# A change to a kernel

A Trainium2 kernel in Tile. Each change is traced through the code before it is run; then its result is given, and at the end why.

## The inputs

From the reference program:

~~~python
kernel_name = 'mk_xattn_ffn_d2_seqx_r4_1a9d7b'
~~~

The reference program's inputs, by name, type and shape:

~~~text
x: float32 [4, 512, 512]
ctx_1024: float32 [4, 512, 256]
L0_xattn_in_proj_w: float32 [512, 256]
L0_xattn_conv_w: float32 [512, 4]
L0_xattn_conv_b: float32 [512]
L0_xattn_x_proj_w: float32 [48, 512]
L0_xattn_dt_proj_w: float32 [512, 16]
L0_xattn_dt_proj_b: float32 [512]
L0_xattn_A_log: float32 [512, 16]
L0_xattn_D: float32 [512]
L0_ffn_gate_weight: float32 [64, 512]
L0_ffn_gate_up_proj: float32 [64, 384, 512]
L0_ffn_down_proj: float32 [64, 512, 192]
L0_ffn_similarity: float32 [64, 64]
L1_xattn_Wq: float32 [512, 2048]
L1_xattn_Wk: float32 [256, 2048]
L1_xattn_Wv: float32 [256, 2048]
L1_xattn_Wo: float32 [2048, 512]
L1_xattn_gq: float32 [128]
L1_xattn_gk: float32 [128]
L1_ffn_w1: float32 [2048, 512]
L1_ffn_w2: float32 [512, 2048]
~~~

## The kernel

This version passes the check below. Parts that the changes do not touch are left out, as marked.

~~~python
from contextlib import ExitStack
import concourse.bass as bass
import concourse.tile as tile
from concourse import mybir
from concourse._compat import with_exitstack
from concourse.masks import make_identity
F32 = mybir.dt.float32
F16 = mybir.dt.float16
BF16 = mybir.dt.bfloat16
F8 = mybir.dt.float8e4
I16 = mybir.dt.int16
I32 = mybir.dt.int32
# ... lines 13 to 16 left out
PSUM = bass.MemoryType.PSUM
DRAM = bass.MemoryType.DRAM
P = 128
B, S, DM = 4, 512, 512
NT = B * S // P
NC = DM // P
CTX = 256
# ... lines 24 to 26 left out
E, TOPK, SEL, FI = 64, 8, 4, 192
THRESH = 0.5
FL = FI - P
ROOMS = ((352, 2), (328, 4), (312, 8), (300, 12), (292, 16), (284, 24), (276, 30), (268, 36),
         (264, 40), (256, 46), (248, 54), (240, 58), (232, E))
THREE = 40
FIRST = 3
LESS = [(m - less, end) for (m, end), less in zip(ROOMS, [m for m, _ in ROOMS[1:]] + [0])]
ROOM = [next(m for m, end in ROOMS if i < end) for i in range(E)]
BASE = [2 * i + min(i, THREE) for i in range(E + 1)]
ROWS = [sum(ROOM[:i]) for i in range(E + 1)]
NB = BASE[E]
# ... lines 39 to 45 stand in the diff
class Common:
    def __init__(self, tc, pool):
        nc = tc.nc
        self.tc, self.nc, self.pool = tc, nc, pool
        self.ident = pool.tile([P, P], F32, name="ident")
        make_identity(nc, self.ident)
        self.ones = pool.tile([P, P], F32, name="ones")
        nc.vector.memset(self.ones, 1.0)
        self.half = pool.tile([P, 1], F32, name="mhalf")
        nc.vector.memset(self.half, -0.5)
    def gains(self, w):
        nc, pool = self.nc, self.pool
        g = pool.tile([HD, 2], F32, name="gains")
        nc.gpsimd.dma_start(g[:, 0:1], w["gq"])
        nc.gpsimd.dma_start(g[:, 1:2], w["gk"])
        self.gkq = pool.tile([HD, 1], F32, name="gkq")
        nc.gpsimd.tensor_tensor(self.gkq, g[:, 0:1], g[:, 1:2], ALU.mult)
        nc.gpsimd.tensor_scalar(self.gkq, self.gkq, HD ** -0.5, None, ALU.mult)
def rsqrt(nc, pool, out, v, tag):
    shape = list(out.shape)
    r = pool.tile(shape, F32, name=f"rs_r_{tag}", tag=f"rs_r_{tag}")
    t = pool.tile(shape, F32, name=f"rs_t_{tag}", tag=f"rs_t_{tag}")
# ... lines 68 to 73 left out
def layernorm_stats(nc, pool, xs, tag):
    n = len(xs)
    mv = pool.tile([P, n, 2], F32, name=f"mv_{tag}", tag=f"mv_{tag}")
    for i, x in enumerate(xs):
        st = pool.tile([P, 6], F32, name=f"st_{tag}", tag=f"st_{tag}")
# ... lines 79 to 85 left out
class Plan:
    def __init__(self):
        self.steps, self.count, self.now = [], 0, 0
    def at(self, time, f, *a):
        self.steps.append((time, self.count, f, a))
        self.count += 1
    def run(self):
        while self.steps:
            step = min(self.steps, key=lambda x: x[:2])
            self.steps.remove(step)
            self.now, _, f, a = step
            f(*a)
class Stats:
    def __init__(self, cm, x_all, pool, work):
        self.cm, self.x_all, self.work = cm, x_all, work
        self.all = [pool.tile([P, 2, 4], F32, name=f"s_all{i}") for i in range(NT // 2)]
        self.rstd, self.nmr = ([t[:, :, k] for t in self.all] for k in (2, 3))
    def pair(self, i):
        nc = self.cm.nc
        mv, rstd, nmr = self.all[i], self.rstd[i], self.nmr[i]
        for t in range(2):
            st = self.work.tile([P, 6], F32, name="s_st")
            nc.vector.bn_stats(st, self.x_all[:, 2 * i + t, :])
# ... lines 109 to 114 left out
class Gate:
    W = E + SEL
    def __init__(self, cm, x_all, w, dr, const, work, rows, turned, psum, stats):
        self.cm, self.x_all, self.dr, self.stats = cm, x_all, dr, stats
        self.work, self.rows, self.turned, self.psum = work, rows, turned, psum
# ... lines 120 to 125 left out
    def norm(self, t):
        nc = self.nc
        n, i = divmod(t, 2)
        xn = self.s[t] = self.rows.tile([P, DM], F32, name="g_xn")
        nc.scalar.activation(xn, self.x_all[:, t, :], AF.Identity,
# ... lines 131 to 138 left out
    def take(self, t):
        if t % 2 == 0:
            self.s["xT"] = self.work.tile([P, NC, 2, P], F32, name="g_xT")
        self.nc.scalar.copy(self.s["xT"][:, :, t % 2, :], self.s.pop(t))
# ... lines 143 to 177 left out
def ssm_phase(ctx, cm, x_all, w, kv, router_stats):
    tc, nc = cm.tc, cm.nc
    pool = {n: ctx.enter_context(tc.tile_pool(name=f"a_p{n}", bufs=n)) for n in (1, 2, 3, 4, 5)}
    cp = ctx.enter_context(tc.tile_pool(name="a_const", bufs=1))
    small = ctx.enter_context(tc.tile_pool(name="a_small", bufs=2))
    dp = ctx.enter_context(tc.tile_pool(name="a_dram", bufs=1, space=DRAM))
    ps = ctx.enter_context(tc.tile_pool(name="a_ps", bufs=1, space=PSUM))
    py = ctx.enter_context(tc.tile_pool(name="a_py", bufs=1, space=PSUM))
    pda = ctx.enter_context(tc.tile_pool(name="a_pda", bufs=2, space=PSUM))
    KC = CTX // P
    NP = DS // 2
    SL = NC * NP
    R = 64
    def load_x(b):
        nc.sync.dma_start(x_all[:, b * NC:(b + 1) * NC, :],
                          w["x"][b * S:(b + 1) * S, :].rearrange("(c p) d -> p c d", p=P))
    st = {}
    def load_ctx(b, again=False):
        t = pool[2].tile([P, KC, S], F32, name="ctxb")
        nc.sync.dma_start(t, w["ctxT"][:, b * S:(b + 1) * S].rearrange("(k p) s -> p k s", p=P))
        if again:
            st[b]["ctx"] = t
            return
        st[b] = dict(ctx=t, u=[], gz=[], delta=[], du=[], bb=[], cb=[],
                     mv=small.tile([P, NC, 2], F32, name="mv"))
    winT = cp.tile([P, KC, DM], F32, name="winT")
    nc.sync.dma_start(winT, w["in_proj_wT"].rearrange("(k p) e -> p k e", p=P))
# ... lines 205 to 210 stand in the diff
        nc.scalar.dma_start(t, w[n])
    negA = cp.tile([P, NC, DS], F32, name="negA")
    nc.scalar.dma_start(negA, w["A_log"].rearrange("(c p) n -> p c n", p=P))
    xpT = cp.tile([P, NC, R], F32, name="xpT")
    nc.vector.memset(xpT[:, :, DR:R // 2], 0.0)
    for at, rows_ in ((slice(0, DR), slice(0, DR)), (slice(R // 2, R), slice(DR, DR + 2 * DS))):
        nc.scalar.dma_start(xpT[:, :, at],
                            w["x_proj_wT"][:, rows_].rearrange("(c p) k -> p c k", p=P))
# ... lines 219 to 227 left out
    bc_dram = dp.tile([B, R // 2, S], F32, name="bc_dram")
# ... lines 229 to 233 left out
    def project_in(b, c):
        s = st[b]
        s["pin"] = ps.tile([P, S], F32, name="pin")
        for k in range(KC):
            nc.tensor.matmul(s["pin"], winT[:, k, c * P:(c + 1) * P], s["ctx"][:, k, :],
                             start=k == 0, stop=k == KC - 1)
    def take_in(b):
        t = st[b]["xin"] = pool[2].tile([P, S + DC - 1], F32, name="xin", tag="dA")
        nc.vector.memset(t[:, 0:DC - 1], 0.0)
        nc.scalar.copy(t[:, DC - 1:], st[b]["pin"])
    def conv(b, c, j):
        s = st[b]
        if j == 0:
            s["pin"] = ps.tile([P, S], F32, name="pc", tag="pin")
        nc.tensor.matmul(s["pin"], taps[:, c, j, :], s["xin"][:, j:j + S], start=j == 0, stop=j == DC - 1)
    def take_conv(b, c):
        u = pool[5].tile([P, S], F32, name="u")
        nc.scalar.activation(u, st[b]["pin"], AF.Identity, bias=vecs["conv_b"][:, c:c + 1])
        st[b]["u"].append(u)
    def conv_0(c):
        s = st[0]
        pin = s["pin", c] = (py if c == 1 else ps).tile([P, S], F32, name="pin0",
                                                        tag=("pa", "yT", "pin", "pv")[c])
        for k in range(KC):
            nc.tensor.matmul(pin, winT[:, k, c * P:(c + 1) * P], s["ctx"][:, k, :],
                             start=k == 0, stop=k == KC - 1)
    def take_conv_0(c):
# ... lines 261 to 263 left out
        pin = s.pop(("pin", c))
        nc.scalar.copy(t[:, DC - 1:], pin)
        u = pool[5].tile([P, S], F32, name="u")
        nc.scalar.activation(u, pin, AF.Identity, bias=vecs["conv_b"][:, c:c + 1],
                             scale=vecs["conv_w"][:, c, DC - 1:])
        s["u"].append(u)
# ... lines 270 to 282 left out
    def stats(b, c):
        sts = small.tile([P, 6], F32, name="st_a")
        nc.vector.bn_stats(sts, x_all[:, b * NC + c, :])
# ... lines 286 to 295 left out
    def silu_gz(b):
        s = st[b]
        for c in range(NC):
            gz = pool[4].tile([P, S], F32, name="gz")
            nc.scalar.activation(gz, x_all[:, b * NC + c, :], AF.Silu, bias=s["nmr"][:, c:c + 1],
                                 scale=s["rstd"][:, c:c + 1])
            s["gz"].append(gz)
        tables(nc)
    def project(b):
        pd = st[b]["pd"] = ps.tile([R, S], F32, name="pd", tag="pa")
# ... lines 306 to 311 left out
    def rows(b, g):
        for name, row in (("bb", g * NG), ("cb", DS + g * NG)):
# ... lines 314 to 316 left out
            st[b][name].append(t)
    def dt(b, c):
        pdt = st[b]["pdt"] = ps.tile([P, S], F32, name="pdt", tag="pa")
        nc.tensor.matmul(pdt, dtT[:, c * P:(c + 1) * P], st[b]["xd"][0:DR + 1, :], start=True,
                         stop=True)
    def steps_a(b):
# ... lines 323 to 325 left out
        s["relu"] = pool[2].tile([P, S], F32, name="delta")
# ... lines 327 to 330 left out
        s = st[b]
        nc.scalar.activation(s["pdt"], s["e"], AF.Identity, bias=cm.ones[:, 0:1])
        s["ln"] = pool[1].tile([P, S], F32, name="ln", tag="yg")
        nc.scalar.activation(s["ln"], s["pdt"], AF.Ln)
    def steps_b(b):
        s = st[b]
        t, delta = s.pop("pdt"), s.pop("relu")
        nc.vector.scalar_tensor_tensor(t, t, 1.0, s["e"], ALU.subtract, ALU.subtract)
# ... lines 339 to 351 stand in the diff
    def load_wv(n):
        g = n // (S // P) % (H // HG)
        cols = slice(g * HG * HD, (g + 1) * HG * HD)
        wvs[n // (S // P)] = t = pool[2].tile([P, KC, HG * HD], F32, name="Wv")
        nc.sync.dma_start(t, w["Wv"][:, cols].rearrange("(k p) e -> p k e", p=P))
    def values(b, n, Wv):
        g, kc = divmod(n, S // P)
        pv = pvs[b, n] = ps.tile([P, HG * HD], F32, name="pv")
        at = slice(kc * P, (kc + 1) * P)
        for k in range(KC):
            nc.tensor.matmul(pv, st[b]["ctx"][:, k, at], Wv[:, k, :], start=k == 0,
                             stop=k == KC - 1)
    def take_values(b, n):
        g, kc = divmod(n, S // P)
        v = pool[2].tile([P, HG * HD], F32, name="v")
        nc.scalar.copy(v, pvs.pop((b, n)))
# ... lines 368 to 379 stand in the diff
            b, c, i = seq[q]
            dAs[q] = (pool[2].tile([P, 2, S], F32, name="dA") if early else
                      pda.tile([P, 2, S], F32, name="dA"))
            for j in range(2):
                n = 2 * i + j
                nc.scalar.activation(dAs[q][:, j, :], st[b]["delta"][c], AF.Exp,
                                     scale=negA[:, c, n:n + 1])
    def scan(q):
# ... lines 388 to 391 left out
        dA, dBu = dAs.pop(q), dBus.pop(q)
# ... lines 393 to 397 left out
    def turn_onto(yT, t, first, last):
        for lc in range(NC):
            nc.tensor.matmul(yT[:, lc, :], t[:, lc * P:(lc + 1) * P], cm.ident,
                             is_transpose=True, start=first and lc == 0, stop=last,
                             skip_group_check=True)
    def sums(q):
# ... lines 404 to 406 left out
        if i == 0:
            yTs[b, c] = py.tile([P, NC, P], F32, name="yT")
# ... lines 409 to 416 left out
    def gate(b, c):
        s = st[b]
        pg = ps.tile([P, NC, P], F32, name="pgz", tag="pa")
# ... lines 420 to 426 left out
    def result(b, c):
        t = pool[1].tile([P, NC, P], F32, name="yg")
        nc.vector.tensor_tensor(t, yTs.pop((b, c)), st[b]["gzT"], ALU.mult)
        xv = x_all[:, b * NC:(b + 1) * NC, c * P:(c + 1) * P]
        nc.gpsimd.tensor_tensor(xv, xv, t, ALU.add)
    def ahead(b, s):
# ... lines 433 to 436 left out
        if s == 20 and b + 1 < B:
            load_ctx(b + 1)
        if s == 20 and b + 1 == B:
# ... lines 440 to 448 left out
        if s in (26, 28, 30):
            rows(b, (s - 26) // 2)
    def ahead_ends(b, s):
        if s in (22, 28):
            decays((b - 1) * SL + s + 2, early=True)
# ... lines 454 to 464 left out
    keys = Keys(cm, w, kv, cm.k_small, lambda n: pool[1].tile([P, S], F32, name=f"k_{n}"),
                lambda shape, name: ps.tile(shape, F32, name=name, tag=banks[name]),
                lambda b: (st[b]["ctx"], 0))
    key_plan = {}
    def key_at(q, ends, f, *a):
        key_plan.setdefault((q, ends), []).append((f, a))
    def key_task(b, h, bank):
        banks.update(pk=bank, kpss="pv")
        keys.task(b, h)
    def plan_key(q, b, h, bank):
        key_at(q, True, key_task, b, h, bank)
        key_at(q + 2, False, keys.evict)
        key_at(q + 2, True, keys.squares)
        key_at(q + 3, False, keys.take)
    for b in range(B - 1):
        for j, (s, bank) in enumerate(((14, "pa"), (22, "pin"), (24, "pin"), (26, "pin"), (30, "pin"))):
# ... lines 481 to 489 stand in the diff
            f(*a)
    for c in range(NC):
        conv_0(c)
    for c in range(NC):
        take_conv_0(c)
        taps_0(c)
        make_taps(c)
        if c > 1:
            silu_0(c - 2)
    silu_0(2)
    silu_0(3)
    project(0)
    take_project(0)
    rows(0, 0)
    for c in range(NC):
# ... lines 505 to 521 stand in the diff
        if ahead_of:
            take_values(*last)
        decays(q + 1)
        key_steps(q, False)
        if b > 0 and q % SL == 1:
            rows(b, DS // NG - 1)
        if i == 2 and q > 2:
            result(*seq[q - 3][:2])
        scan(q)
        if i == 1:
# ... lines 532 to 537 stand in the diff
            take_gate(b, c)
        to = seq[q // NP * NP + NP][0:2] if q + NP < len(seq) else None
        if to is not None:
            if i == 3:
                steps_a(to[0])
                steps_ln(to[0])
            if i == 5:
                step_du(to[0])
        if b + 1 < B:
# ... lines 547 to 551 left out
        if q % 2:
            values((b + 1) % B, q % SL // 2, wvs[q // 8])
        elif q > 0 and not ahead_of:
            take_values(*last)
        last = (b + 1) % B, q % SL // 2
        sums(q - 1)
        if to is not None:
            if i == 2:
                dt(*to)
            if i == 4:
                steps_b(to[0])
        if b + 1 < B:
# ... lines 564 to 569 left out
    for q in (len(seq), len(seq) + 1):
        for ends in (False, True):
            key_steps(q, ends)
    assert not key_plan
    result(B - 1, NC - 1)
def bmid(ap, n):
    return ap.unsqueeze(1).to_broadcast([ap.shape[0], n, ap.shape[1]])
@with_exitstack
def moe_phase(ctx, cm, x_all, w, kv, dr, router_stats, out):
# ... lines 579 to 581 left out
    ssm_phase(cm, x_all, w, kv, router_stats)
    keep = ctx.enter_context(tc.tile_pool(name="b_keep", bufs=1))
    dp = ctx.enter_context(tc.tile_pool(name="b_dram", bufs=1, space=DRAM))
    y_dram = dp.tile([ROWS[E], DM], F32, name="y_dram")
    z_dram = dp.tile([NOV * P, DM], F32, name="z_dram")
    r = dict(wk=keep.tile([P, NT, TOPK], F32, name="wk"),
# ... lines 588 to 593 left out
    with ExitStack() as es:
# ... lines 595 to 597 left out
        keys = Keys(cm, w, kv, cm.k_small, None, None, None)
        with tc.tile_pool(name="e_w", bufs=4) as wp:
            ex = Experts(cm, w, dr, y_dram, r, wp)
            route(cm, x_all, w, dr, router_stats, r, more, late, keys, ex)
            ctx_k = ex.run(tern, more, late, keys, kv)
        order.close()
        many = nc.values_load(r["many"][0:1, 0:1], min_val=0, max_val=NOV)
        with tc.If(many > 0):
            rest(cm, x_all, w, dr["xn"], z_dram, r, many)
    with tc.manual_schedule():
        attend(cm, x_all, w, kv, y_dram, r["wk"], r["pos"], tern, late, ctx_k, keys.wk, out)
@with_exitstack
def combine(ctx, cm, x_all, y_dram, wk, pos):
    gp = ctx.enter_context(cm.tc.tile_pool(name="b_comb", bufs=8))
    for t in range(NT):
        for k in range(TOPK):
            combine_slot(cm, gp, x_all, y_dram, wk, pos, t, k)
def combine_slot(cm, pool, x_all, y_dram, wk, pos, t, k):
    nc = cm.nc
    yg = gather(nc, pool, "yg", DM, y_dram[:, :], pos[:, t, k:k + 1])
    nc.vector.scalar_tensor_tensor(x_all[:, t, :], yg, wk[:, t, k:k + 1], x_all[:, t, :],
                                   ALU.mult, ALU.add)
@with_exitstack
def route(ctx, cm, x_all, w, dr, router_stats, r, more, late, keys, ex):
    tc, nc = cm.tc, cm.nc
    cp = ctx.enter_context(tc.tile_pool(name="r_const", bufs=1))
    p2 = ctx.enter_context(tc.tile_pool(name="r_p2", bufs=2))
    p3 = ctx.enter_context(tc.tile_pool(name="r_p3", bufs=3))
    ps = ctx.enter_context(tc.tile_pool(name="r_ps", bufs=1, space=PSUM))
# ... lines 627 to 633 left out
    def small_psum(shape, dtype=F32):
        return ps.tile(shape, dtype, name="psmall")
    def iota(shape, name, pattern, mult=0, dtype=I32, long=False):
        t = late.tile(shape, dtype, name=name, tag="hq") if long else cp.tile(shape, dtype, name=name)
        gp.iota(t, pattern=pattern, base=0, channel_multiplier=mult)
        return t
    def cast(t, name, dtype=F32):
        f = c[name] = cp.tile(list(t.shape), dtype, name=name)
# ... lines 642 to 652 left out
    def made(name, shape, pattern, mult=0, dtype=F32):
        casts.append((iota(shape, f"{name}_i", pattern, mult, long=name == "bias"), name, dtype))
    def before():
# ... lines 656 to 658 left out
        casts.append((t, "before", F16))
# ... lines 660 to 667 left out
    router = Gate(cm, x_all, w, dr, cp, p2, p3, pt2, pl1, router_stats)
    nc.sync.dma_start(sim, w["similarity"])
    k_ctx = cp.tile([P, CTX // P, S], F32, name="k_ctx")
    left = [(1, h) for h in list(range(H // 2, H)) + list(range(5, H // 2))]
    left += [(b, h) for b in (2, 3) for h in range(5, H // 2)]
    banks = dict(pk="k", kpss="k")
    def load_keys():
        gp.dma_start(k_ctx, w["ctxT"][:, S:2 * S].rearrange("(k p) s -> p k s", p=P))
        keys.load(H // 2, H, late, "hid", gp)
        keys.load(5, H // 2, more, "slot_tmp", gp)
        load_ctx(2, more, "wt")
    ctx = {1: k_ctx}
# ... lines 680 to 683 left out
    def key_row(n):
# ... lines 685 to 689 left out
        kTs.append(kTs.pop(0))
        return kTs[-1]
    keys.row = key_row
    keys.psum = lambda shape, name: pl1.tile(shape, F32, name=name, tag=banks[name])
    keys.ctx = lambda b: (ctx[b], 0)
    def some_key(pk="k", kpss="g_plT"):
        banks.update(pk=pk, kpss=kpss)
        keys.task(*left.pop(0))
# ... lines 698 to 704 left out
    def count(t):
# ... lines 706 to 710 left out
        if i == 0:
            c["mT", h] = ps.tile([E, HALF, P], F16, name=f"pm{h}", tag=f"big{h}")
# ... lines 713 to 751 left out
    def remap(h):
        pm = ps.tile([P, HALF, E], F32, name=f"pc{h}", tag=f"big{h}")
# ... lines 754 to 757 left out
    def add_half():
        with nc.allow_low_precision("whole numbers up to 8"):
            vec.tensor_reduce(half_sum, chosen[:, 0:HALF, :].rearrange("p t e -> p e t"), AX.X, ALU.add)
    def ranks(h):
        pr = c["rank", h] = ps.tile([P, HALF, E], F32, name=f"pr{h}", tag=f"big{h}")
# ... lines 763 to 777 left out
        at = slice(h * HALF, (h + 1) * HALF)
# ... lines 779 to 784 left out
    def decode(h):
        at = slice(h * HALF, (h + 1) * HALF)
        v = p2.tile([P, HALF, TOPK], I32, name="v")
        vec.tensor_scalar(v, top[:, at, :], -1.0, None, ALU.add)
        for out, op, by in ((col, ALU.arith_shift_right, 7), (lin, ALU.bitwise_and, P - 1)):
            t = p2.tile([P, HALF, TOPK], I32, name="v2")
            vec.tensor_scalar(t, v, by, None, op)
# ... lines 792 to 828 left out
        c["at"] = cp.tile([E, E], F16, name="at")
        vec.tensor_scalar(c["at"], c["e"][0:E, :], place, None, ALU.is_equal)
    def weight_rows():
        pp = small_psum([P, E])
        pe.matmul(pp, c["lanes"], c["at"], start=True, stop=True)
        rows = cp.tile([P, E], F32, name="rows")
        vec.tensor_scalar(rows, pp, float(P), c["lane"], ALU.mult, ALU.add)
        vec.tensor_copy(r["widx"], rows)
    def to_places():
        ls = cp.tile([P, 3, E], F16, name="ls")
        act.copy(ls, c["list"].rearrange("p (a e) -> p a e", a=3))
        pl = ps.tile([E, 3, P], F16, name="plT", tag="big0")
# ... lines 841 to 844 left out
        pk = ps.tile([P, 3, E], F32, name="ptok", tag="big1")
        for a in range(3):
            pe.matmul(pk[:, a, :], lT[:, a, :], c["at"], start=True, stop=True)
        vec.tensor_copy(r["tok"], pk)
# ... lines 849 to 872 left out
    for t in range(2):
        ahead("take", t)
        ahead("norm", t + 2)
    for t in range(0, NT, 2):
        ahead("turn", t + 2)
        keys.squares()
        router.logits(t + 1)
        keys.take()
        ahead("take", t + 2)
# ... lines 882 to 884 left out
        ahead("take", t + 3)
        router.exps(t + 1)
        ahead("norm", t + 5)
        if 2 <= t <= 14:
            some_key(kpss="k")
            keys.evict()
# ... lines 891 to 900 left out
    keys.squares()
    keys.take()
    counts(NT - 2)
    assert not casts
    def key_ends():
        keys.squares()
        keys.take()
    def two_keys():
        some_key("g_pl")
        key_ends()
        keys.evict()
    T = 0
    plan.at(T + 0.6, some_key)
    plan.at(T + 0.6, keys.evict)
    plan.at(T + 0.7, mapping)
    plan.at(T + 0.8, two_keys)
    plan.at(T + 4.8, key_ends)
# ... lines 918 to 926 left out
    plan.at(U - 0.3, keys.evict)
    plan.at(U - 0.2, two_keys)
    plan.at(U + 0.1, key_ends)
    for t in (4, 7, 10, 13):
        plan.at(U + 1.8 * t + 3.1, some_key)
        plan.at(U + 1.8 * t + 3.1, keys.evict)
        plan.at(U + 1.8 * (t + 1) + 3.1, key_ends)
# ... lines 934 to 941 left out
    for f in (some_key, keys.evict, two_keys, key_ends):
# ... lines 943 to 945 left out
class Keys:
    KC = CTX // P
    KB = S // P
    def __init__(self, cm, w, kv, small, row, psum, ctx, direct=None):
        self.cm, self.nc, self.w, self.kv = cm, cm.nc, w, kv
        self.small, self.row, self.psum, self.ctx, self.direct = small, row, psum, ctx, direct
        self.wk = {}
        self.pk = self.sq = self.pss = None
    def load(self, h0, h1, pool, tag, queue=None):
        t = pool.tile([P, self.KC, (h1 - h0) * HD], F32, name="k_w", tag=tag)
        for h in range(h0, h1, HG):
            cols = slice(h * HD, min(h + HG, h1) * HD)
            (queue or self.nc.sync).dma_start(t[:, :, cols.start - h0 * HD:cols.stop - h0 * HD],
                                   self.w["Wk"][:, cols].rearrange("(k p) e -> p k e", p=P))
        for h in range(h0, h1):
            self.wk[h] = t[:, :, (h - h0) * HD:(h - h0 + 1) * HD]
    def task(self, b, h):
        ctx, at = self.ctx(b)
        pk = self.psum([HD, S], "pk")
        for k in range(self.KC):
            self.nc.tensor.matmul(pk, self.wk[h][:, k, :], ctx[:, k, at:at + S], start=k == 0,
                                  stop=k == self.KC - 1)
        self.pk = b, h, pk
    def evict(self):
        if self.pk is None:
            return
        b, h, pk = self.pk
        sq, kT = self.row("sq"), self.row("kT")
        self.nc.scalar.activation(sq, pk, AF.Square)
        self.nc.scalar.activation(kT, pk, AF.Copy, scale=self.cm.gkq)
        self.nc.sync.dma_start(self.kv["k"][b, h], kT)
        self.pk, self.sq = None, (b * H + h, sq)
    def squares(self):
        if self.sq is None:
            return
        i, sq = self.sq
        pss = self.psum([P, self.KB], "kpss")
        for j in range(self.KB):
            self.nc.tensor.matmul(pss[:, j:j + 1], sq[:, j * P:(j + 1) * P], self.cm.ones[:, 0:1],
                                  start=True, stop=True)
        self.sq, self.pss = None, (i, pss)
    def take(self):
        if self.pss is None:
            return
        i, pss = self.pss
        if self.direct is None:
            ms = self.small.tile([P, self.KB], F32, name="k_ms")
        else:
            ms, self.direct = self.direct[:, 0:self.KB], self.direct[:, self.KB:]
        self.nc.scalar.activation(ms, pss, AF.Copy, bias=EPS, scale=1.0 / HD)
        if self.direct is None:
            self.nc.sync.dma_start(self.kv["ms"][:, i * self.KB:(i + 1) * self.KB], ms)
        self.pss = None
# ... lines 999 to 1004 left out
class Expert:
    def __init__(self, cm, wp, sp, yp, ps, pg, po, w, xn_dram):
        self.cm, self.nc = cm, cm.nc
        self.wp, self.sp, self.yp, self.ps, self.pg, self.po = wp, sp, yp, ps, pg, po
# ... lines 1009 to 1050 left out
        at = slice(2 * P, 2 * P + n)
# ... lines 1052 to 1073 left out
    def down(self, s, outs):
        nc, n, h, wd, W = self.nc, s["n"], s["h"], s["wd"], DM // 2
        rows = [slice(j * P, j * P + m) for j, m in enumerate(n)]
# ... lines 1077 to 1104 left out
class Experts:
    def __init__(self, cm, w, dr, y_dram, r, wp):
        self.cm, self.w, self.dr, self.y_dram, self.r, self.wp = cm, w, dr, y_dram, r, wp
        self.st = [{} for _ in range(E)]
# ... lines 1109 to 1124 left out
    def run_in(self, ctx, tern, more, late, keys, kv):
        cm, ex, st = self.cm, self.ex, self.st
        tc = cm.tc
        ex.sp = ctx.enter_context(tc.tile_pool(name="e_s", bufs=2))
        ex.yp = ctx.enter_context(tc.tile_pool(name="e_y", bufs=3))
        ex.ps = ctx.enter_context(tc.tile_pool(name="e_ps", bufs=2, space=PSUM))
        ex.pg = ctx.enter_context(tc.tile_pool(name="e_pg", bufs=3, space=PSUM))
        ex.po = ctx.enter_context(tc.tile_pool(name="e_po", bufs=3, space=PSUM))
        ex.tp = ctx.enter_context(tc.tile_pool(name="e_xt", bufs=1))
# ... lines 1134 to 1143 left out
        for i in range(E + 2):
# ... lines 1145 to 1155 left out
            if i >= 2:
                ends = list(range(ROWS[i - 2], ROWS[i - 1], P)) + [ROWS[i - 1]]
# ... lines 1158 to 1166 left out
    ctx = {}
    for b, tag in ((2, "Th"), (3, "hq")):
        ctx[b] = late.tile([P, CTX // P, S], F32, name="k_ctx", tag=tag)
# ... lines 1170 to 1172 left out
def slot_tasks(cm, dr, kv, r, pool, ps):
# ... lines 1174 to 1181 left out
    def rooms():
# ... lines 1183 to 1193 left out
        first = c["first"] = pool.tile([E, 1], F32, name="s_first")
# ... lines 1195 to 1231 left out
        at = slice(q * NC, (q + 1) * NC)
# ... lines 1233 to 1249 left out
            vec.tensor_tensor(codes, codes, bmid(c["first"], NT), ALU.add)
# ... lines 1251 to 1262 left out
            vec.tensor_reduce(r["wk"][:, :, k:k + 1], tmp, AX.X, ALU.add)
# ... lines 1264 to 1266 left out
        vec.tensor_tensor(r["wk"], r["wk"], f, ALU.mult)
        vec.tensor_scalar(f, top, -1.0, 0.0, ALU.add, ALU.max)
        vec.tensor_copy(r["pos"], f)
    KB = S // P
# ... lines 1271 to 1278 left out
    def key_norms(step):
# ... lines 1280 to 1288 left out
        else:
# ... lines 1290 to 1292 left out
            rows = pool.tile([P, P], F32, name="krows")
# ... lines 1294 to 1308 left out
def rest(ctx, cm, x_all, w, xn_dram, z_dram, r, many):
    tc, nc = cm.tc, cm.nc
    vec, gp = nc.vector, nc.gpsimd
    cp = ctx.enter_context(tc.tile_pool(name="o_const", bufs=1))
    p2 = ctx.enter_context(tc.tile_pool(name="o_p2", bufs=2))
    shape = [P, NT, TOPK]
    def iota(shape, name, pattern, mult=0, dtype=F32):
# ... lines 1316 to 1328 left out
    with tc.tile_pool(name="o_ps", bufs=1, space=PSUM) as ps:
        ends = []
# ... lines 1331 to 1385 left out
        for name, op, by in (("blk", ALU.arith_shift_right, 7), ("lin", ALU.bitwise_and, P - 1)):
            ti = cp.tile(shape, I32, name=f"o_{name}_i")
            vec.tensor_scalar(ti, rowi, by, None, op)
            f = cp.tile(shape, F32, name=f"o_{name}")
            vec.tensor_copy(f, ti)
            parts.append(f)
        ptok = ps.tile([P, NOV], F32, name="o_ptok")
# ... lines 1393 to 1403 left out
        vec.tensor_scalar(done, iota_b[0:E, :], ends[1], None, ALU.is_ge)
        pe = ps.tile([P, NOV], F32, name="o_pe")
        nc.tensor.matmul(pe, cm.ones[0:E, :], done, start=True, stop=True)
        rows = cp.tile([P, NOV], F32, name="o_rows")
        vec.tensor_scalar(rows, pe, float(E - 1), None, ALU.min)
        vec.tensor_scalar(rows, rows, float(P), lane, ALU.mult, ALU.add)
        vec.tensor_copy(widx, rows)
# ... lines 1411 to 1415 left out
    ps = ctx.enter_context(tc.tile_pool(name="o_eps", bufs=1, space=PSUM))
    pg = ctx.enter_context(tc.tile_pool(name="o_pg", bufs=3, space=PSUM))
    ex = Expert(cm, wp, wp, wp, ps, pg, ps, w, xn_dram)
    with tc.For_i(0, many, 1) as i:
        at = wp.tile([P, 2], I32, name="o_at")
# ... lines 1421 to 1427 left out
    combine(cm, x_all, z_dram, wo, pos)
class Ternary:
    def __init__(self, cm, keep, w):
        self.cm, self.w = cm, w
# ... lines 1432 to 1436 left out
    def tasks(self, pool, ps):
        cm, nc = self.cm, self.cm.nc
# ... lines 1439 to 1450 left out
        loads = [(n, c) for n in range(2) for _ in range(2) for c in range(2 * NC)]
        ready = []
        def fetch():
            if loads:
                ready.append(load(*loads.pop(0)))
# ... lines 1456 to 1459 left out
        def mean(n):
            one = pool.tile([P, 1], F32, name="wone")
            nc.vector.tensor_reduce(one, self.part[n], AX.X, ALU.add)
            def left():
                pm = ps.tile([P, 1], F32, name="pm", tag="pt")
# ... lines 1465 to 1485 left out
def attend(ctx, cm, x_all, w, kv, y_dram, wk, pos, tern, late, ctx_k, wk_k, out):
# ... lines 1487 to 1493 left out
    W4 = HG * HD
    KB = S // P
    NG4 = H // HG
    half = pool[1].tile([P, HG], F32, name="half")
    nc.vector.memset(half, -0.5)
    groups = [(b, g) for b in range(B) for g in range(NG4)]
    heads = [(b, g, h) for b, g in groups for h in range(HG)]
    xnTs, st = {}, {}
    ks, vs, eTs, oTs, es = {}, {}, {}, {}, {}
    rows = [(t, k) for t in range(NT) for k in range(TOPK)]
    ygs = []
    def fetch(n, into=None):
        for _ in range(n):
            t, k = rows.pop(0)
# ... lines 1508 to 1511 left out
            ygs.append((yg, t, k))
    def add(n):
        for _ in range(n):
            yg, t, k = ygs.pop(0)
            nc.vector.scalar_tensor_tensor(x_all[:, t, :], yg, wk[:, t, k:k + 1], x_all[:, t, :],
                                           ALU.mult, ALU.add)
    def stats(t, name):
        sts = small.tile([P, 6], F32, name=f"st_{name}")
        nc.vector.bn_stats(sts, x_all[:, t, :])
# ... lines 1521 to 1526 left out
        st[name, t] = mv, rstd
    def normed(t, name):
        mv, rstd = st.pop((name, t))
        xn = st[name, t] = pool[1].tile([P, DM], F32, name=f"xn_{name}")
        nc.vector.tensor_scalar(xn, x_all[:, t, :], mv[:, 0:1], rstd, ALU.subtract, ALU.mult)
# ... lines 1532 to 1547 left out
    def load_o(b, g, h0=0, h1=HG):
        s = st[b, g]
        if h0 == 0:
            s["Wo"] = pool[2].tile([P, HG, DM], F32, name="Wo")
# ... lines 1552 to 1554 left out
    def load_kv(n):
        if n < len(heads):
            b, g, h = heads[n]
            kT = pool[3].tile([HD, S], F32, name="kT")
            nc.sync.dma_start(kT, kv["k"][b, g * HG + h])
            rk = pool[2].tile([HD, S], F32, name="rk")
            first = (b * H + g * HG + h) * KB
            r = kv["r"][first:first + KB, :].rearrange("n p -> (n p)")
            nc.sync.dma_start(rk, r.unsqueeze(0).to_broadcast([HD, S]))
            vs[n] = pool[4].tile([P, KB, HD], F32, name="v")
            nc.sync.dma_start(vs[n], kv["v"][b, g, :, :, h * HD:(h + 1) * HD])
            ks[n] = kT, rk
    def norm_k(n, by=nc.gpsimd):
        if n < len(heads):
            kT, rk = ks[n]
            by.tensor_tensor(kT, kT, rk, ALU.mult)
            ks[n] = kT
    def queries(b, g, i):
        s = st[b, g]
        pq = pmm.tile([P, HG, HD], F32, name="pq", tag="pmm")
# ... lines 1575 to 1577 left out
        sq = pool[1].tile([P, HG, HD], F32, name="sq")
        nc.scalar.activation(sq, pq, AF.Square)
        s["q"] = pq, sq
    def norm_q(b, g):
        pq, sq = st[b, g]["q"]
        ms = small.tile([P, HG], F32, name="qms")
        nc.vector.tensor_reduce(ms, sq, AX.X, ALU.add)
        rq = small.tile([P, HG], F32, name="rq")
        nc.gpsimd.tensor_scalar(ms, ms, 1.0 / HD, EPS, ALU.mult, ALU.add)
        nc.gpsimd.tensor_tensor(rq, ms, half, ALU.pow)
        st[b, g]["q"] = pq, rq
    def scale_q(b, g):
        pq, rq = st[b, g]["q"]
        qn = st[b, g]["q"] = pool[1].tile([P, HG, HD], F32, name="qn")
        nc.vector.tensor_tensor(qn, pq, rq.unsqueeze(2).to_broadcast([P, HG, HD]), ALU.mult)
    def turn_q(b, g, i):
        s = st[b, g]
        if i == 0:
            s["qT"] = pool[2].tile([HD, HG, S], F32, name="qT")
        qn = s.pop("q")
        pt = ptr.tile([P, HG, P], F32, name="pqt", tag="pt")
        for h in range(HG):
# ... lines 1600 to 1617 left out
    def by_dma(n, i):
        if not HG <= n < len(heads) - 1:
            return False
        return i < (3 if n < len(heads) - HG else 2)
    def split(n, i):
        e, _ = es.pop((n, i))
# ... lines 1624 to 1634 left out
        at = slice(i * P, (i + 1) * P)
# ... lines 1636 to 1644 left out
    def join_q(b, g, i):
        s = st[b, g]
        if i == 0:
            s["qT"] = pool[2].tile([HD, HG, S], F32, name="qT")
        join_planes(s["qT"][:, :, :], turned.pop((b, g, "q", i)), i)
    def turn(n, i):
        if n not in eTs:
            eTs[n] = pool[1].tile([P, KB, S], F32, name="eT")
        e, _ = es.pop((n, i))
# ... lines 1654 to 1657 left out
    def values(n):
        po = pav.tile([HD, S], F32, name="po")
# ... lines 1660 to 1662 left out
        oTs[n] = pool[7].tile([HD, S], F32, name="oT")
        nc.scalar.copy(oTs[n], po)
    def project(j, i, pool=pmm, tag="pmm"):
        b, g = groups[j]
        px = pool.tile([P, DM], F32, name="px", tag=tag)
        for h in range(HG):
            nc.tensor.matmul(px, oTs[j * HG + h][:, i * P:(i + 1) * P], st[b, g]["Wo"][:, h, :],
                             start=h == 0, stop=h == HG - 1)
        st["px", i] = px
    def take_projected(j, i):
        xv = x_all[:, groups[j][0] * NC + i, :]
        nc.vector.tensor_tensor(xv, xv, st.pop(("px", i)), ALU.add)
    NH = DH // P
    CH = 512
# ... lines 1677 to 1739 left out
        at = slice(n * CH, (n + 1) * CH)
# ... lines 1741 to 1753 left out
    def ffn_y(t):
        *_, de = ff.pop(t)
        po = ff.pop(("po", t))
        y = ff[t] = pool[1].tile([P, DM], F32, name="y", tag="sq" if t >= NT - NC else "y")
        nc.vector.scalar_tensor_tensor(y, po, de, x_all[:, t, :], ALU.mult, ALU.add)
# ... lines 1759 to 1761 left out
    def put(where, u, f, *a):
        where.setdefault(u, []).append((f, *a))
    last = len(groups) - 1
    for n, (b, g, h) in enumerate(heads):
        j = n // HG
        u = n * KB
        if j < last and j > 0:
# ... lines 1769 to 1772 left out
            if h < HG - 1:
# ... lines 1774 to 1777 left out
        if j < last and j > 0 and h == HG - 1:
# ... lines 1779 to 1786 left out
        at = n % H
        if b + 1 < B:
# ... lines 1789 to 1799 left out
        if b > 0 and h == 1:
# ... lines 1801 to 1807 left out
            for k, at in enumerate((8, 9, 12, 12)):
# ... lines 1809 to 1821 left out
    n_ms = len(KEYS_LATE) * KB
    ms = pool[1].tile([P, n_ms], F32, name="k_ms")
    def key_row(n):
        if n == "sq":
            return pool[2].tile([P, S], F32, name="k_sq", tag="planes")
        return pool[7].tile([P, S], F32, name=f"k_{n}", tag="oT")
    def key_bank(shape, name):
        if name == "kpss":
            return pav.tile(shape, F32, name=name, tag="po")
        return psc.tile(shape, F32, name=name, tag="psc")
# ... lines 1832 to 1843 stand in the diff
    for n in range(NC * TOPK):
        at = n % 16 - KB
        if n >= 16 and 0 <= at < KB:
            at = -1
        later(START + n * GAP, fetch, 1, places[at] if at >= 0 else None)
        later(START + n * GAP + FLIGHT, add, 1)
    left = list(KEYS_LATE)
    def key_task():
        keys.task(*left.pop(0))
        keys.evict()
    def key_ends():
        keys.squares()
        keys.take()
    def some_keys():
        keys.task(*left.pop(0))
        keys.squares()
        keys.evict()
        keys.take()
    for i in range(H // 2):
        later(2.6 * i, some_keys)
    later(FRONT + 0.4, key_ends)
    for i in range(NC):
        end = START + ((i + 1) * TOPK - 1) * GAP + FLIGHT
        later(end + 0.1, stats, i, "c")
        later(end + 2.3, normed, i, "c")
        at = FRONT + i * WINDOW
        later(at, turn_x, i)
        later(at + 0.5, key_task)
        later(at + 2.2, queries, 0, 0, i)
        later(at + 5.6, key_ends)
        later(at + 6.4, norm_q, 0, 0)
# ... lines 1875 to 1881 stand in the diff
        later(at + 13, key_ends)
        later(at + 14, turn_q, 0, 1, i)
        if i < KB - 1:
            later(at + 14.7, weights, 0, i)
        if i < KB - 2:
            later(at + 15, turn, 0, i)
    for f, n, time in ((load_q, 0, 9.5), (load_kv, 0, 14.5), (load_q, 1, 17.5), (load_kv, 1, 44),
                       (load_kv, 2, 50)):
        later(time, f, n)
    for n in range(3):
        later(FRONT + (0, 2.5, 3.2)[n] * WINDOW + 9, norm_k, n, nc.vector)
    def last_norms():
        rsqrt(nc, small, ms, ms, "late")
    def last_keys():
        pr = ptr.tile([n_ms, P], F32, name="pkr", tag="pt")
        nc.tensor.transpose(pr, ms, cm.ident)
# ... lines 1898 to 1906 stand in the diff
    load_q(2)
    load_o(0, 0)
    load_kv(3)
    put(back, KB * 3 + 4, last_norms)
    put(back, KB * 5 + 4, last_keys)
    for u in range(KB, len(heads) * KB + 2):
        n, i = divmod(u, KB)
        if n < len(heads):
# ... lines 1915 to 1917 left out
        before, landed = divmod(u - 2, KB), divmod(u - 3, KB)
        behind = i == 1 and n < len(heads) - HG
# ... lines 1920 to 1940 left out
    t0 = (B - 1) * NC
    def first(i):
# ... lines 1943 to 1947 left out
    def inner(i):
# ... lines 1949 to 1953 left out
        for k in (0, 2, 1, 3):
            part, to = (x[:, k * CH:(k + 1) * CH] for x in (hid, hq))
            if k == 2:
                nc.gpsimd.tensor_scalar(part, part, sc, MAGIC, ALU.mult, ALU.add)
                nc.gpsimd.tensor_scalar(to, part, -MAGIC, 1.0, ALU.add, ALU.mult)
            else:
                nc.vector.tensor_scalar(part, part, sc, MAGIC, ALU.mult, ALU.add)
                if k == 0:
                    nc.gpsimd.tensor_scalar(to, part, -MAGIC, 1.0, ALU.add, ALU.mult)
                else:
                    nc.scalar.activation(to, part, AF.Copy, bias=-MAGIC)
    def rows_out(i):
        t = t0 + i
        *_, de = ff.pop(t)
# ... lines 1968 to 1970 left out
        nc.gpsimd.tensor_tensor(y, y, x_all[:, t, :], ALU.add)
# ... lines 1972 to 1974 left out
    first(0)
    rows_in(0)
    ffn_xT(t0)
    first(1)
    first(2)
# ... lines 1980 to 1989 left out
    first(3)
# ... lines 1991 to 2012 left out
def whole(ctx, tc, io):
    nc = tc.nc
    keep = ctx.enter_context(tc.tile_pool(name="keep", bufs=1))
    x_all = keep.tile([P, NT, DM], F32, name="x_all")
    cm = Common(tc, keep)
    dp = ctx.enter_context(tc.tile_pool(name="kv", bufs=1, space=DRAM))
    kv = dict(v=dp.tile([B, H // HG, P, S // P, HG * HD], F32, name="v_dram"),
              k=dp.tile([B, H, HD, S], F32, name="k_dram"),
              ms=dp.tile([P, B * H * (S // P)], F32, name="ms_dram"),
              r=dp.tile([B * H * (S // P), P], F32, name="r_dram"))
    dr = dict(xn=dp.tile([B * S, DM], F32, name="xn_dram"),
              z=dp.tile([NT, P, 3, Gate.W], F32, name="z_dram"))
    cm.k_small = ctx.enter_context(tc.tile_pool(name="k_small", bufs=2))
    stats = Stats(cm, x_all, keep, cm.k_small)
    moe_phase(cm, x_all, io, kv, dr, stats, io["out"])
def kernel(**inputs):
# ... lines 2029 to 2031 left out
    def get(name):
        return np.asarray(inputs[name])
# ... lines 2034 to 2038 left out
    arrays = {
        "x": get("x").reshape(B * S, DM),
        "ctxT": get("ctx_1024").reshape(B * S, CTX).T,
# ... lines 2042 to 2057 left out
        "Wk": get(c + "Wk"),
        "Wv": get(c + "Wv"),
        "Wo": get(c + "Wo"),
        "gq": get(c + "gq").reshape(HD, 1),
        "gk": get(c + "gk").reshape(HD, 1),
# ... lines 2063 to 2067 left out
    io = {n: nc.dram_tensor(n, v.shape, mybir.dt.from_np(v.dtype), kind="ExternalInput").ap()
          for n, v in arrays.items()}
    io["out"] = nc.dram_tensor("out", (B * S, DM), F32, kind="ExternalOutput").ap()
# ... lines 2071 to 2073 left out
    return r.results[0]["out"].reshape(B, S, DM)
~~~

## The check

Each version is built for the chip and then run in the instruction-level simulator with its race detector on. The run must end, and the outputs must be finite and agree with the reference within bounds. A version can fail by a data race, a semaphore race, a deadlock, NaN or inf, wrong values, a read of memory that it has not written, or a refusal by the build. The simulator fills memory that was never written with NaN and refuses most reads of bytes that still belong to an earlier tile. Tile gives a tile its slot at its first write; tiles of one tag take their slots in the order in which the code first writes them, while other ready work may be reordered; a deadlock over slots is found when the kernel is built. The race detector takes semaphore waits and drains, with what follows from them, as order. Queue order serves between TensorE's matmuls and transposes, except in the row-tile case below; on another engine it does not order a compute instruction's write after an earlier compute instruction's read, whatever the distance. It also counts as data races, when nothing orders them, two engines on one PSUM bank and 32-partition quadrant, reads included; two matmuls from different row tiles of one tiling mode into one bank and quadrant; and two Pool instructions in which different Q7 cores both read or both write the same 16 partitions, the cores being counted from each operand's start partition. A wait on an engine's compute instruction covers its earlier compute instructions. Most reads of SBUF or PSUM bytes last written under another tensor's name are refused, padding included.

## Change 1, to the kernel above

~~~diff
--- before.py
+++ after.py
@@ -39,7 +39,8 @@
 NOV = (B * S * TOPK - (ROOM[-1] - P + 1)) // P
 H, HD = 16, 128
 HG = 4
-KEYS_LATE = [(b, h) for b in (2, 3) for h in range(8, H)]
+EARLY = 3
+KEYS_LATE = [(b, h) for b in (2, 3) for h in range(8, H - EARLY * (b == 3))]
 DH = 2048
 RESET = 1e30
 MAGIC = 12582912.0
@@ -205,6 +206,9 @@
     load_ctx(0)
     load_x(0)
     load_ctx(1)
+    wk_first = pool[2].tile([P, KC, EARLY * HD], F32, name="k_w", tag="Wv",
+                            padded_shape=[P, KC, HG * HD])
+    nc.sync.dma_start(wk_first, w["Wk"][:, 0:EARLY * HD].rearrange("(k p) e -> p k e", p=P))
     vecs = {}
     for n, shape in (("conv_w", [P, NC, DC]), ("conv_b", [P, NC]), ("D", [P, NC])):
         t = vecs[n] = cp.tile(shape, F32, name=f"v_{n}")
@@ -339,13 +343,13 @@
         nc.vector.tensor_tensor(t, s["ln"], t, ALU.subtract)
         nc.vector.tensor_tensor(delta, delta, t, ALU.add)
         s["delta"].append(delta)
-    def step_du(b):
+    def step_du(b, by=nc.gpsimd):
         s = st[b]
         c = len(s["du"])
         delta = s["delta"][c]
         du = pool[2].tile([P, S], F32, name="du")
-        nc.gpsimd.tensor_tensor(du, delta, s["u"][c], ALU.mult)
-        nc.gpsimd.memset(delta[:, 0:1], RESET)
+        by.tensor_tensor(du, delta, s["u"][c], ALU.mult)
+        by.memset(delta[:, 0:1], RESET)
         s["du"].append(du)
     VT = H // HG * (S // P)
     pvs, wvs = {}, {}
@@ -368,12 +372,12 @@
         nc.sync.dma_start(kv["v"][b, g, :, kc, :], v)
     seq = [(b, c, i) for b in range(B) for c in range(NC) for i in range(NP)]
     dBus, dAs, hcs, yTs = {}, {}, {}, {}
-    def inputs(q):
+    def inputs(q, by=nc.gpsimd):
         if q < len(seq):
             b, c, i = seq[q]
             j = i % 2 * 2
             dBus[q] = pool[3].tile([P, 2, S], F32, name="dBu")
-            nc.gpsimd.tensor_tensor(dBus[q], st[b]["bb"][i // 2][:, j:j + 2, :],
+            by.tensor_tensor(dBus[q], st[b]["bb"][i // 2][:, j:j + 2, :],
                                     st[b]["du"][c].unsqueeze(1).to_broadcast([P, 2, S]), ALU.mult)
     def decays(q, early=False):
         if q < len(seq) and q not in dAs:
@@ -481,9 +485,10 @@
             key_at(b * SL + s - 3, False, keys.load, j, j + 1, pool[2], "k_w")
             plan_key(b * SL + s, b + 1, j, bank)
     last_q = (B - 1) * SL
-    for h in range(H):
-        plan_key(last_q + 2 * h, 0, h, "pin")
-    for h, q in ((0, last_q - 8), (HG, last_q + 6), (2 * HG, last_q + 8), (3 * HG, last_q + 16)):
+    ends = [(0, h) for h in range(EARLY, H)] + [(B - 1, h) for h in range(H - EARLY, H)]
+    for i, (b, h) in enumerate(ends):
+        plan_key(last_q + 2 * i, b, h, "pin")
+    for h, q in ((0, last_q - 8), (HG, last_q), (2 * HG, last_q + 2), (3 * HG, last_q + 10)):
         key_at(q, True, keys.load, h, h + HG, pool[2], "dA")
     def key_steps(q, ends):
         for f, a in key_plan.pop((q, ends), ()):
@@ -505,17 +510,38 @@
         stats(0, c)
     norm(0)
     dt(0, 0)
+    firsts = []
+    for h in range(EARLY):
+        at = iter((NT - 2 * h - 2, NT - 2 * h - 1))
+        k = Keys(cm, w, kv, cm.k_small, lambda n, at=at: x_all[:, next(at), :],
+                 lambda shape, name, h=h: (py if name == "pk" and h == 1 else ps).tile(
+                     shape, F32, name=name,
+                     tag="pv" if name == "kpss" else "yT" if h == 1 else "pin"),
+                 lambda b: (st[b]["ctx"], 0))
+        k.wk[h] = wk_first[:, :, h * HD:(h + 1) * HD]
+        firsts.append(k)
+    for h in range(2):
+        firsts[h].task(0, h)
     steps_a(0)
     steps_ln(0)
-    steps_b(0)
-    step_du(0)
-    decays(0)
-    decays(1)
-    inputs(0)
-    inputs(1)
     load_wv(0)
     for g in range(1, DS // NG):
         rows(0, g)
+    firsts[0].evict()
+    firsts[0].squares()
+    firsts[2].task(0, 2)
+    firsts[1].evict()
+    firsts[0].take()
+    firsts[1].squares()
+    steps_b(0)
+    step_du(0, nc.vector)
+    decays(0)
+    firsts[2].evict()
+    firsts[1].take()
+    firsts[2].squares()
+    decays(1)
+    inputs(0, nc.vector)
+    inputs(1)
     for q, (b, c, i) in enumerate(seq):
         inputs(q + 2)
         ahead_of = b + 1 < B and q % 2 == 0 and q > 0
@@ -532,6 +558,7 @@
             direct(b, c)
         if q == 0:
             silu_gz(0)
+            firsts[-1].take()
         if q % SL == 8 and b + 1 < B:
             load_x(b + 1)
         if i == 2:
@@ -1832,12 +1859,11 @@
     keys = Keys(cm, w, kv, small, key_row, key_bank,
                 lambda b: (ctx_k[b], 0), direct=ms)
     keys.wk = wk_k
-    first = KEYS_LATE[0][1]
     steps = []
     def later(time, f, *a):
         steps.append((time, len(steps), f, a))
     START, GAP, FLIGHT = 3.0, 1.35, 6.0
-    FRONT, WINDOW = 21.0, 14.5
+    FRONT, WINDOW = 21.0, 12.0
     wide = [pool[1].tile([P, KB, S], F32, name="yg_first", tag="eT")]
     wide += [pool[2].tile([P, HG, DM], F32, name="yg_more", tag="Wo") for _ in range(2)]
     places = [t[:, k] for t in wide for k in range(KB)]
@@ -1875,7 +1901,8 @@
         later(at + 6.5, queries, 0, 1, i)
         later(at + 8.5, scale_q, 0, 0)
         later(at + 10, turn_q, 0, 0, i)
-        later(at + 10.4, key_task)
+        if i < NC - EARLY:
+            later(at + 10.4, key_task)
         later(at + 10.8, norm_q, 0, 1)
         later(at + 12.1, scores, 0, i)
         later(at + 12.9, scale_q, 0, 1)
@@ -1898,9 +1925,10 @@
         rows = pool[1].tile([n_ms, P], F32, name="k_rows", tag="xn_d")
         nc.scalar.copy(rows, pr)
         for b in (2, 3):
-            at = (b * H + first) * KB
-            nc.sync.dma_start(kv["r"][at:at + n_ms // 2, :],
-                              rows[(b - 2) * n_ms // 2:(b - 1) * n_ms // 2, :])
+            at = [i for i, (c, _) in enumerate(KEYS_LATE) if c == b]
+            to = (b * H + KEYS_LATE[at[0]][1]) * KB
+            nc.sync.dma_start(kv["r"][to:to + len(at) * KB, :],
+                              rows[at[0] * KB:(at[-1] + 1) * KB, :])
     for *_, f, a in sorted(steps, key=lambda x: x[:2]):
         f(*a)
     assert not left
~~~

### Trace

1. The hunks in order.
 - `EARLY = 3`; `KEYS_LATE` shrinks from 16 to 8 + 5 = 13 heads.
 - `wk_first` is loaded in `pool[2]`, tag `Wv`.
 - `step_du` and `inputs` gain an engine argument.
 - The last batch's key plan gets a new list `ends`, and the `dA` loads move to `last_q`, +2 and +10.
 - The prologue adds three `Keys` objects on banks `pin`, `yT` and `pv`, with rows in `x_all` blocks 10 to 15; `rows(0, g)` moves up.
 - `firsts[-1].take()` is added at q = 0.
 - In `attend`, `first` goes, and `WINDOW` falls from 14.5 to 12.0.
 - The `at + 10.4` task runs only for `i < NC - EARLY`.
 - The export of late norms is indexed by batch.

2. Weights of the early heads. The DMA fills [P, 2, 384] of `wk_first`; task h reads columns 128h to 128h+127, so at most 383. Its slot is padded to the Wv size. `load_wv(0)` takes the second slot, and a third Wv tile waits for the release after `firsts[2].task`, which comes earlier in the code. Closed.

3. PSUM in the prologue. `conv_0` leaves `pin`, `yT` and `pv` after `take_conv_0`. Task 0 takes `pin`, task 1 `yT`. `firsts[0].evict()` reads `pin` before `firsts[2].task` writes it. `pv` goes to squares 0, take 0, squares 1, take 1, squares 2, then take 2 at q = 0. `values` first allocates `pv` at q = 1, and the first `yT` of `sums` follows evict 1. There is no cycle.

4. Rows in `x_all`. For h = 0, 1, 2 the pairs (sq, kT) are blocks (14, 15), (12, 13), (10, 11), each [P, 512]. ACT writes both before PE reads sq and the DMA reads kT. `load_x(2)` comes at q = 40 and `load_x(3)` at q = 72, so these overwrites are later tracked accesses to the same tensor. `gkq` must exist by then; the call of `gains` is left out.

5. Vector variants. `by.tensor_tensor(du, delta, ...)` and `by.memset(delta[:, 0:1], RESET)` have SBUF operands only, legal on VectorE. The memset follows a read of delta on one queue; the dependency tracker sees the write-after-read on the tile. `decays(0)` follows the memset in code, so it sees RESET. `inputs(0, nc.vector)` reads `bb[0]`, loaded by `rows(0, 0)`, and du.

6. Key plan of the last batch. With SL = 32, `last_q` = 96. `ends` has 13 + 3 = 16 entries: h = 3 at 96, 4..7 at 98..104, 8..11 at 106..112, 12..15 at 114..120, then batch 3 heads 13..15 at 122, 124, 126. Loads: heads 0..3 at 88, 4..7 at 96, 8..11 at 98, 12..15 at 106. At 96 the task for h = 3 was appended first, and 4..7 end at 104, before 106. The two `dA` slots suffice. The last take is at q = 129, which the tail loop covers. Batch 3's context was loaded before the second load of batch 0's, so it keeps its own slot of the two.

7. Count in `attend`. `some_keys` pops 8, `at + 0.5` pops 4, `at + 10.4` pops 1 (i = 0 only): 13, so `assert not left` holds. `n_ms` = 52. The export gives batch 2 rows 0..31 to r rows 160..191 and batch 3 rows 32..51 to 224..243. Rows 244..255 rest on `key_norms`, whose lines are left out.

8. Does each popped key also get its squares and its take? `key_task` is `keys.task(...)` then `keys.evict()`, and evict sets `self.pk, self.sq = None, (b * H + h, sq)` unconditionally. Only `squares` consumes `self.sq`, so two key_tasks without `key_ends` between them lose a key. Steps run sorted by time with FRONT = 21.
 - `some_keys` at 0, 2.6, ..., 18.2: task, squares of the previous, evict, take. The eighth is finished by `key_ends` at 21.4.
 - Window 0, at = 21: task at 21.5, ends at 26.6, task at 31.4, ends at 34.
 - Window 1, at = 33: task at 33.5, ends at 38.6 and 46.
 - Window 2, at = 45: task at 45.5, ends at 50.6 and 58.
 - Window 3, at = 57: task at 57.5, ends at 62.6 and 70.

9. Between 31.4 and 33.5 no `key_ends` runs. The evict at 33.5 therefore overwrites the `sq` of the key from 31.4; the ends at 34 serves only the key of 33.5. Under the old WINDOW the next task stood at 21 + 14.5 + 0.5 = 36... corrected: 21 + 14.5 + 0.5 = 36.0, after the ends at 34, so no key was lost. The remaining tasks at 45.5 and 57.5 each find `sq` empty: ends at 34 and 46 precede them.

10. Consequence. Takes number 8 + 1 (21.5) + 1 (33.5) + 1 (45.5) + 1 (57.5) = 12. `take` gives four columns of `direct` in sequence, so columns 0..47 of `ms` are written and 48..51 are not. `last_norms` then runs `rsqrt(nc, small, ms, ms, "late")` over all 52 columns, and `nc.tensor.transpose(pr, ms, cm.ident)` reads all of them. No printed line initialises `ms`; it comes from `pool[1].tile([P, n_ms], ...)` only. Norms from the lost head on would also be shifted by one head, but that shows later.

11. Other effect of the shorter window: `scores(0, i)` at +12.1 now has a `key_task` on `psc` at the next +0.5 before `weights` at +14.7. The pool lines are left out, so a fault there stays only possible.

12. Weighing. The lost squares follow from Python order alone, on every schedule. The forecast is that `rsqrt` meets four columns of `ms` that nobody wrote, holding NaN fill or an earlier tile's bytes, and that this read is refused before wrong norms or NaN reach the output.

Verdict before the run: it reads memory that it has not written, or goes out of bounds (chance of passing: 4 in 100).

### Result

The version read memory that it had not written, or went out of bounds.

~~~text
RuntimeError: Attempt to read data for sbuf tensor k_ms_12464 (id: 2221) accessed memory that's potentially conflicting with
  - tok_4241 (line 623, id: 738)
~~~

## Trying a fix

Steps 8 to 10 found this fault. The refused read is of `k_ms_12464`, whose unwritten columns 48 to 51 lie on bytes of `tok_4241`. A repair must run `key_ends` between 31.4 and 33.5; bringing the `at + 13` call forward keeps `WINDOW` at 12.0.

~~~diff
--- before.py
+++ after.py
@@ -1907,5 +1907,5 @@
         later(at + 12.1, scores, 0, i)
         later(at + 12.9, scale_q, 0, 1)
-        later(at + 13, key_ends)
+        later(at + 12.3, key_ends)
         later(at + 14, turn_q, 0, 1, i)
         if i < KB - 1:
~~~

The call now falls at 33.3, after the evict at 31.4 and before the task at 33.5. The calls at 45.3, 57.3 and 69.3 find nothing pending, so thirteen takes fill 52 columns. The `po` bank has no printed user here, and the `psc` order of the failing version already built. The left-out `key_norms` must still supply norm rows 244 to 255; wrong values there, or an earlier race reported late, are the remaining risk. Chance of passing: 82 in 100.

The patched version passed the check.

The pass confirms that thirteen takes now fill `ms`, and that `key_norms`, guessed at in the forecast, raises no failure; the patched version was not run on a chip. The patch cures the fault and gives up no part of the change. "A repair must run `key_ends` between 31.4 and 33.5" is too narrow: by the code, delaying the 33.5 task past the call at 34 would also close it.

## Why change 1 failed

The deciding rule comes from the code: one `Keys` object holds one pending `sq`, so `squares` has to run between two calls of `evict` that each find a pending `pk`. Before the change the next task stood at 36.0, after the call at 34. By the same code a chip would be harmed (not run): the sums of (3, 9) are lost, heads (3, 10) to (3, 12) put theirs one head too early, and the last four columns hold stale bytes.

The trace in hindsight. The forecast was right: the read was refused. Steps 8 to 10 decided it, and recounting bears out their times and counts. Only the word "unconditionally" in step 8 is too strong: `evict` returns at once where `self.pk is None`; in `key_task` a `keys.task` always comes first, so the overwrite stands. Step 11 stayed open because the lines creating the `psc` pool are left out; the patched version keeps that order of `scores`, `key_task` and `weights` and passed, so no build or simulator failure lies there. Steps 4 and 7 leaned on left-out lines for the call of `gains` and for `key_norms`; the pass of the patched version answers both in the simulator.

To carry over. When a change shortens the period of a time-sorted plan whose steps share a one-entry pending state, list the merged times across the window edge and check that each producer's consumer runs before the next producer.
